# A change to a kernel

A Trainium2 kernel in raw Bass. Each change is traced through the code before it is run; then its result is given, and at the end why.

## The inputs

From the reference program:

~~~python
kernel_name = 'mk_gnn_preln_d2_gnn_r8_7b115a'
~~~

The reference program's inputs, by name, type and shape:

~~~text
x: float32 [12500, 128]
src: int32 [212500]
dst: int32 [212500]
edge_type_8: int32 [212500]
L0_gnn_W_rel: float32 [8, 128, 128]
L0_gnn_W_self: float32 [128, 128]
L0_gnn_b_conv: float32 [128]
L0_gnn_ln1_g: float32 [128]
L0_gnn_ln1_b: float32 [128]
L0_gnn_ln2_g: float32 [128]
L0_gnn_ln2_b: float32 [128]
L0_gnn_W1: float32 [128, 512]
L0_gnn_b1: float32 [512]
L0_gnn_W2: float32 [512, 128]
L0_gnn_b2: float32 [128]
L1_gnn_coeffs_t: float32 [3]
L1_gnn_lin_weight: float32 [3, 128, 128]
L1_gnn_lin_bias: float32 [3, 128]
L1_gnn_att_src: float32 [3, 1, 4, 32]
L1_gnn_att_dst: float32 [3, 1, 4, 32]
~~~

## The kernel

This version passes the check below. Parts that the changes do not touch are left out, as marked.

~~~python
import concourse.bass as bass
import numpy as np
from concourse import mybir
from contextlib import ExitStack
P = 128
N, E, D, R, H = 12500, 212500, 128, 8, 512
HEADS, HC = 4, 32
BLOCKS = -(-N // P)
TAIL_ROWS = N - (BLOCKS - 1) * P
CHUNKS = 16
GROUP = CHUNKS * P
GROUPS = -(-E // GROUP)
# ... lines 13 to 15 left out
WIDE = 14
ROUNDS = BLOCKS // WIDE
TURNS = 2
FIRST_TURN = 2
EARLY = 6
STORES = 4
STORE_W = STORES * R * D
XT = D + HEADS
HD = HC + 1
# ... lines 25 to 42 left out
assert AHEAD - 1 == (MAIN - 3) // SLOTS - LAG and (BLOCKS + SHIFT) % QUAD == 0 and BLOCKS % WIDE == 0 and FIRST_TURN + -(-CHUNKS // TURNS) <= WIDE and EARLY < WIDE - 4 and BLOCKS % BATCH == 0 and GROUPS % SLOTS == 0 and BLOCKS % 2 == 0 and (MAIN - 3) % SLOTS == 0
# ... lines 44 to 54 left out
class Chain:
    def __init__(self, eng, sem, base=0):
        self.eng, self.sem, self.base, self.n = eng, sem, base, 0
    def step(self, ins):
        self.beside(ins)
        self.wait()
    def beside(self, ins):
        self.n += 1
        ins.then_inc(self.sem, 1)
# ... lines 64 to 85 left out
        self.sem = sem
# ... lines 87 to 113 left out
def build(nc, x, src, dst, typ, W_rel, W_self, b_conv, g1, b1n, g2, b2n, W1, b1, W2, b2,
# ... lines 115 to 120 left out
    with ctx:
        sb = lambda name, shape, dt=f32: ctx.enter_context(nc.sbuf_tensor(name, shape, dt))
        pb = lambda name, shape, dt=f32: ctx.enter_context(nc.psum_tensor(name, shape, dt))
        sem = lambda name: ctx.enter_context(nc.semaphore(name))
# ... lines 125 to 170 left out
        A, Y, X = (sb(name, [P, QUAD, D]) for name in ("A", "Y", "X"))
# ... lines 172 to 176 left out
        G = sb("G", [P, SLOTS, CHUNKS, XT])
        onehot = sb("onehot", [P, CHUNKS, P])
        M = sb("M", [P, CHUNKS, HEADS, HD])
# ... lines 180 to 182 left out
        Z = sb("Z", [P, 5, HEADS])
# ... lines 184 to 187 left out
        z = sb("z", [P, CHUNKS, HEADS])
        z2 = sb("z2", [P, CHUNKS, HEADS])
        place = sb("place", [P, 3])
        inv = sb("inv", [P, QUAD, HEADS])
        rel0 = sb("rel0", [P, CHUNKS])
        nkey = sb("nkey", [P, CHUNKS])
        fresh = sb("fresh", [P, CHUNKS])
        low1 = sb("low1", [P, CHUNKS])
        runs = sb("runs", [P, CHUNKS])
        away = sb("away", [P, CHUNKS])
        g_flat = G[:, :, :, :].rearrange("p s a b -> p (s a b)")
        o_flat = onehot[:, :, :].rearrange("p a b -> p (a b)")
        m_flat = M[:, :, :, :].rearrange("p c h k -> p (c h k)")
        edges2 = lambda flat: flat[:, 0:GROUPS * CHUNKS].rearrange("p (g c) -> p g c", c=CHUNKS)
        dst_flat, key_flat = o_flat[0:GROUPS, 0:GROUP], m_flat[0:GROUPS, 0:GROUP]
        dst_raw, src_raw = dst_flat.bitcast(i32), key_flat.bitcast(i32)
        typ_flat = g_flat[0:GROUPS, STORE_W + 4 * D:STORE_W + 4 * D + GROUP]
        typ_raw = typ_flat.bitcast(i32)
        by_chunk = lambda flat, c: flat.rearrange("g (p c) -> g c p", c=CHUNKS)[:, c, :]
        s_flat = agg[:, BLOCKS + 1:, :].rearrange("p b d -> p (b d)")
        linw = s_flat[:, 0:3 * D].rearrange("p (k d) -> p k d", k=3)
        wcomb = s_flat[:, 3 * D:4 * D]
        a8 = s_flat[:, 4 * D:5 * D + 2 * HEADS]
        small = s_flat[:, 5 * D + 2 * HEADS:5 * D + 2 * HEADS + 12]
        linb, atts, acomb, bcomb = small[:, 0:3], small[:, 3:9].rearrange("p (k b) -> p k b", k=2), small[:, 9:11], small[:, 11:12]
        turn = s_flat[:, 5 * D + 24:5 * D + 24 + GROUPS].bitcast(i32)
        xw = g_flat[:, 0:STORE_W].rearrange("p (s n) -> p s n", s=STORES)
        hs = g_flat[:, STORE_W:STORE_W + 2 * D].rearrange("p (s n) -> p s n", s=2)
        hT = g_flat[:, STORE_W + 2 * D:STORE_W + 4 * D].rearrange("p (s n) -> p s n", s=2)
        hid = w_all[:, 0:2 * H].rearrange("p (s n) -> p s n", s=2)
        xt_sbuf = w_all[:, 0:QUAD * XT].rearrange("p (j k) -> p j k", k=XT)
        tT = Y[:, :, :].rearrange("p j d -> p (j d)")
        w_self = w_all[:, R * D:]
        self_row = w_all[:, 0:H].rearrange("p (j d) -> p j d", j=QUAD)
        self_col = w_all[:, H:2 * H]
        agg_flat = agg[:, :, :].rearrange("p b d -> p (b d)")
        S = agg_flat[:, 0:(BLOCKS + 1) * XT].rearrange("p (b k) -> p b k", k=XT)
        w_flat = w_all[:, 0:2 * RUNS * P]
        miss = w_flat[:, 0:RUNS * P].bitcast(bf16).rearrange("p (s j d) -> p s j d", s=2, j=RUNS)
        hit = w_flat[:, RUNS * P:2 * RUNS * P].rearrange("p (j d) -> p j d", j=RUNS)
        prod = w1[:, :].rearrange("p (c q j) -> p c q j", c=CHUNKS, j=RUNS)
        w2_flat = w2[:, :, :].rearrange("p c d -> p (c d)")
        cand = w2_flat[:, 0:256].rearrange("p (j h c) -> p j h c", j=RUNS, h=HEADS)
        in_run = w2_flat[:, 256:384].rearrange("p (s j c) -> p s j c", s=2, j=RUNS)
        off_run = w2_flat[:, 384:512].rearrange("p (s j c) -> p s j c", s=2, j=RUNS)
        keyed = cand[:, :, 0, :]
        compact = m_flat[0:GROUPS, 0:GROUPS]
        e_flat = edge[:, :, :].rearrange("p c q -> p (c q)")
        first4, late, touch, order4 = (e_flat[0:GROUPS, k * QUADS:(k + 1) * QUADS] for k in (0, 1, 2, 4))
        compact4 = e_flat[0:QUADS, 3 * QUADS:4 * QUADS]
        ones = iota1[:, 0:1]
        quad = pb("quad", [P, 2048])
        banks = [quad[:, k * 512:k * 512 + 512] for k in range(4)] + [pb(f"bank{i}", [P, 512])[:, :] for i in range(4, 8)]
        pick_key = banks[5][:, RUNS * 2 * HEADS:RUNS * 2 * HEADS + 2 * CHUNKS].rearrange("p (k c) -> p k c", k=2)
        row_ps = banks[7][:, 0:3 * D].rearrange("p (k d) -> p k d", k=3)
        node_key = banks[7][:, 3 * D:3 * D + 2 * CHUNKS].rearrange("p (k c) -> p k c", k=2)
        rest_key = banks[7][:, 3 * D + 2 * CHUNKS:3 * D + 3 * CHUNKS]
        picks = [onehot[:, :, :], m_flat[:, 0:CHUNKS * P].rearrange("p (a b) -> p a b", b=P)]
        s_const, s_pool, s_load, s_edges, s_weights, s_rows, s_ident = (sem(n) for n in (
# ... lines 247 to 254 stand in the diff
            "h_norm", "h_ready", "hT_ps", "hT_sb", "xw_ps", "xwB_ps", "xwA_sb", "xwB_sb"))
        s_store = [sem(f"s_store{k}") for k in range(STORES)]
        tables_ready = [sem("tables_ready0"), sem("tables_ready1")]
        idx_ready = [sem("idx_ready0"), sem("idx_ready1")]
        gathered = [[sem(f"gathered{k}_{i}") for i in range(SLOTS)] for k in range(2)]
        last_gathered = [sem(f"last_gathered{k}") for k in range(PARTS)]
        oh_ready, agg_done, c_group = (sem(n) for n in ("oh_ready", "agg_done", "c_group"))
        again_free, again_idx, again_gathered = sem("again_free"), sem("again_idx"), sem("again_gathered")
        again_oh, again_done, c_again = sem("again_oh"), sem("again_done"), sem("c_again")
        c_dense = sem("c_dense")
        agg_set, self_rows, self_t, self_sb, self_ps, self_done = (sem(n) for n in (
            "agg_set", "self_rows", "self_t", "self_sb", "self_ps", "self_done"))
        s_xt, s_mid, s_back, mid_ready, dense_over = (sem(n) for n in ("s_xt", "s_mid", "s_back", "mid_ready", "dense_over"))
        (input_done, y_read, norm2_done, norm3_done, affine_done, gelu_done, t_ps, t_sb, up_ps, up_sb,
         down_ps, xt_ps, xt_sb) = (sem(n) for n in (
             "input_done", "y_read", "norm2_done", "norm3_done", "affine_done", "gelu_done", "t_ps", "t_sb",
             "up_ps", "up_sb", "down_ps", "xt_ps", "xt_sb"))
        idx_turned, state_set, c_att, c_list, c_prep = (sem(n) for n in ("idx_turned", "state_set", "c_att", "c_list", "c_prep"))
        groups, listed = Attention(sem, "group"), Attention(sem, "listed")
        rest_free, rest_idx, rest_gathered = sem("rest_free"), sem("rest_idx"), sem("rest_gathered")
        fin_done, s_out, c_fin = sem("fin_done"), sem("s_out"), sem("c_fin")
        DST_BANKS = (3, 6, 4, 5)
        def turns_of(b):
            n = (b - FIRST_TURN) * TURNS
            return [k for k in range(n, n + TURNS) if 0 <= k < CHUNKS]
        dve_stop, pe_stop, sp_stop, pool_stop, act_stop = (Stops(sem(f"{n}_stop")) for n in ("dve", "pe", "sp", "pool", "act"))
        def load_block(eng, g):
            return eng.value_load(plan[0:1, bass.ds(g, 1), 0:1], min_val=0, max_val=BLOCKS - 1)
        def load_count(eng):
            return eng.value_load(count[0:1, 0:1], min_val=1, max_val=GROUPS)
        def load_rest(eng, i):
            ways = eng.value_load(rest[0:1, 2, bass.ds(i, 1)], min_val=1, max_val=BLOCKS * RUNS)
            passes = eng.value_load(rest[0:1, 3, bass.ds(i, 1)], min_val=0, max_val=GROUPS * BLOCKS * RUNS)
            return ways, passes
        def rest_block(i):
            return rest[0:1, 1, bass.ds(i, 1)]
        def load_redo(eng, i):
            return eng.value_load(redo[0:1, bass.ds(i, 1)], min_val=0, max_val=BLOCKS - QUAD)
        def load_late(eng, i):
            return eng.value_load(redo[0:1, bass.ds(i, 1)], min_val=0, max_val=first_of(AHEAD) - QUAD)
        def load_redo_count(eng):
            return eng.value_load(redo_count[0:1, 0:1], min_val=1, max_val=QUADS)
        def load_rest_group(eng, i):
            return eng.value_load(rest[0:1, 0, bass.ds(i, 1)], min_val=0, max_val=GROUPS - 1)
        def load_rows(eng, lo, hi, done):
            eng.dma_start(x_res[:, lo:hi, :], x[lo * P:hi * P, :].rearrange("(b p) d -> p b d", p=P)).then_inc(done, 16)
        def load_x(eng, q):
            lo, hi = q * BATCH, min((q + 1) * BATCH, BLOCKS - 1)
            eng.dma_start(x_res[:, lo:hi, :], x[lo * P:hi * P, :].rearrange("(b p) d -> p b d", p=P)).then_inc(s_x[lo // WIDE], 16)
        block = ctx.enter_context(nc.Block())
        @block.sync
        def _(sp):
            full = (GROUPS - 1) * GROUP
            load_rows(sp, 0, EARLY // 2, s_early)
            sp.dma_start(w_all[:, 0:R * D].rearrange("p (r e) -> p r e", r=R), W_rel.rearrange("r d e -> d r e")).then_inc(s_weights, 16)
            sp.dma_start(w_all[:, R * D:], W_self).then_inc(s_weights, 16)
            sp.dma_start(rows[:, 0, :], b_conv.rearrange("(o d) -> o d", o=1).to_broadcast([P, D])).then_inc(s_rows, 16)
            sp.wait_ge(s_edges_set, 3)
            sp.wait_ge(s_x[0], 16 * (WIDE // BATCH))
            for tile, arr in ((src_raw, src), (typ_raw, typ), (dst_raw, dst)):
# ... lines 315 to 371 left out
        def _(pool):
# ... lines 373 to 389 left out
            g.tensor_scalar(key_flat, src_raw, float(R), None, ALU.mult).then_inc(edges_ready, 1)
            g.tensor_copy(typ_flat, typ_raw).then_inc(edges_ready, 1)
            pool.wait_ge(edges_ready, 2)
            g.tensor_tensor(key_flat, key_flat, typ_flat, ALU.add).then_inc(edges_ready, 1)
            g.tensor_copy(dst_flat, dst_raw).then_inc(edges_ready, 1)
# ... lines 395 to 450 left out
            def att_gather(gr, s, first=False):
                pool.wait_ge(idx_ready[1], gr + 1)
                if not first:
                    pool.wait_ge(groups.msg_ready, (gr - SLOTS) * 3 + 3)
                    pool.wait_ge(groups.tail_ready, gr - SLOTS + 1)
                elif s == MAIN % SLOTS:
                    pool.wait_ge(rest_free, n + 1)
                pool_stop(pool)
                gather(xt_table, s, XT, gathered[1][s])
            for s in range(SLOTS):
                att_gather(s, s, True)
            for i in range(0, (MAIN - SLOTS) // SLOTS):
                for s in range(SLOTS):
                    att_gather(i * SLOTS + s + SLOTS, s)
            for gr in range((MAIN // SLOTS) * SLOTS, MAIN):
                att_gather(gr, gr % SLOTS)
        @block.scalar
        def _(act):
            a = nc.scalar
            load_rows(act, EARLY // 2, EARLY, s_early)
            load_rows(act, EARLY, WIDE - 4, s_x[0])
            load_rows(act, WIDE - 4, WIDE, s_x[0])
            for q in (2, 3):
                load_x(act, q)
            def load_ahead(i, j):
                q = (i + 2) * (WIDE // BATCH) + j // BATCH
                if j % BATCH == 2 and q < BATCHES:
                    if q == BATCHES - 1:
                        act.wait_ge(s_const, 1)
                    load_x(act, q)
                if j == WIDE - 1 and i + 3 == ROUNDS:
                    act.dma_start(x_res[0:TAIL_ROWS, BLOCKS - 1, :], x[(BLOCKS - 1) * P:N, :]).then_inc(s_x[ROUNDS - 1], 16)
            def load_weights(i, j):
                if (i, j) == (1, 0):
                    act.dma_start(w1[:, :], W1).then_inc(s_load, 16)
                if (i, j) == (1, 4):
                    act.dma_start(w2[:, :, :], W2.rearrange("(c p) d -> p c d", p=P)).then_inc(s_load, 16)
                if (i, j) == (1, 6):
                    act.wait_ge(s_const, 2)
                    act.dma_start(linw[:, :, :], lin_w.rearrange("b o i -> o b i")).then_inc(s_load, 16)
                for k, v in enumerate((g1, b1n, b2)):
                    if (i, j) == (2, 4 * k):
                        act.dma_start(rows[:, k + 1, :], v.rearrange("(o d) -> o d", o=1).to_broadcast([P, D])).then_inc(s_load, 16)
                if (i, j) == (3, 0):
                    act.dma_start(coef[:, :], coeffs.rearrange("(o d) -> o d", o=1).to_broadcast([P, 3])).then_inc(s_load, 16)
                with nc.allow_non_contiguous_dma("small columns"):
                    if (i, j) == (3, 4):
                        act.dma_start(cols[:, 0:1], g2.rearrange("(p o) -> p o", o=1)).then_inc(s_load, 16)
                    if (i, j) == (3, 6):
                        act.dma_start(cols[:, 1:2], b2n.rearrange("(p o) -> p o", o=1)).then_inc(s_load, 16)
                    if (i, j) == (4, 0):
                        act.dma_start(b1col[:, :], b1.rearrange("(c p) -> p c", p=P)).then_inc(s_load, 16)
                    if (i, j) == (4, 4):
                        act.dma_start(linb[:, :], lin_b.rearrange("b o -> o b")).then_inc(s_load, 16)
                    if (i, j) == (4, 6):
                        act.dma_start(atts[:, 0, :], att_src.rearrange("b q h c -> (q h c) b")).then_inc(s_load, 16)
                    if (i, j) == (4, 12):
                        act.dma_start(atts[:, 1, :], att_dst.rearrange("b q h c -> (q h c) b")).then_inc(s_load, 16)
            act.sem_inc(xwB_sb, 2)
# ... lines 510 to 519 stand in the diff
            act.wait_ge(s_rows, 16)
            act.wait_ge(early_norm, 1)
# ... lines 522 to 527 stand in the diff
                        act.wait_ge(h_norm, 1)
                    if j == WIDE - 2 and i + 1 < ROUNDS:
                        act.wait_ge(h_norm, i + 2)
                    evict_high(i * WIDE + j, j)
                    load_ahead(i, j)
                    load_weights(i, j)
                    if j == BATCH:
                        a.activation(agg[:, i * WIDE:(i + 1) * WIDE, :], rows[:, 0:1, :].to_broadcast([P, WIDE, D]), ACT.Copy).then_inc(agg_set, 1)
            def first_indices(k, slots):
                for s in slots:
                    a.copy(idx[:, s, :], idx_all[:, s, :]).then_inc(idx_ready[k], 1)
# ... lines 539 to 545 stand in the diff
                group = load_rest_group(act, i)
                act.wait_ge(again_free, free)
                act_stop(act)
                a.copy(idx[:, AGAIN, :], idx_all[:, bass.ds(group, 1), :].rearrange("p a c -> p (a c)")).then_inc(again_idx, 1)
            def load_indices(gr):
                act.wait_ge(gathered[0][seat(gr)], 16 * CHUNKS * (use_of(gr) - 1))
                a.copy(idx[:, seat(gr), :], idx_all[:, gr, :]).then_inc(idx_ready[0], 1)
            act.wait_ge(s_plan, 2)
            n = load_count(act)
            act.wait_ge(gathered[0][AGAIN], 16 * CHUNKS)
            again_index(0, 1)
            for gr in range(SLOTS, 2 * SLOTS - 1):
                load_indices(gr)
            with act.Fori(0, n) as i:
                again_index(i + 1, i + 2)
            act.wait_ge(again_idx, n + 1)
            act_stop(act)
            for gr in range(2 * SLOTS - 1, (LAG + 1) * SLOTS):
                load_indices(gr)
            def row_of(tile, lo, j):
                return tile[:, bass.ds(lo + j, 1), :].rearrange("p a d -> p (a d)")
            def input_norm(n, lo):
                if not isinstance(n, int) or n:
                    act.wait_ge(xt_ps, n)
                act_stop(act)
                for j in range(QUAD):
                    a.activation(Y[:, j, :], row_of(x_res, lo, j), ACT.Relu,
                                 bias=shift_all[:, bass.ds(lo + j, 1)], scale=rstd_all[:, bass.ds(lo + j, 1)]).then_inc(input_done, 1)
            def first_gelu(n):
                act.wait_ge(affine_done, n + 1)
                a.activation(A[:, :, :], A[:, :, :], ACT.Gelu).then_inc(gelu_done, 1)
            def turned(n, k, func):
                act.wait_ge(t_ps, n * 2 + k + 1)
                act_stop(act)
                a.activation(tT, banks[0][:, :], func).then_inc(t_sb, 1)
            def forward(n):
                act.wait_ge(y_read, n + 1)
                turned(n, 0, ACT.Copy)
                if not isinstance(n, int) or n:
                    act.wait_ge(s_xt, n * 16)
                for c in range(H // P):
                    act.wait_ge(up_ps, n * (H // P) + c + 1)
                    a.activation(hid[:, c % 2, :], banks[1 + c % 2][:, :], ACT.Gelu, bias=b1col[:, c:c + 1]).then_inc(up_sb, 1)
            def self_scalar(m, count):
                for j in range(count):
                    a.activation(self_row[:, j, :], row_of(x_res, m * QUAD, j), ACT.Relu,
                                 bias=shift_all[:, bass.ds(m * QUAD + j, 1)], scale=rstd_all[:, bass.ds(m * QUAD + j, 1)]).then_inc(self_rows, 1)
                act.wait_ge(self_t, m + 1)
                a.copy(self_col[:, 0:count * P], banks[0][:, 0:count * P]).then_inc(self_sb, 1)
            def quad_scalar(n, lo, last, own):
                if not last:
                    load_indices(n * SLOTS + (LAG + 1) * SLOTS)
                if own:
                    if not isinstance(n, int) or n:
                        act.wait_ge(s_xt, n * 16)
                    self_scalar(n, QUAD)
                    if last:
                        self_scalar(n + 1, BLOCKS - AHEAD * QUAD)
                input_norm(n, lo)
                if not last:
# ... lines 606 to 623 left out
            def att_scalar(kind, n, k, s):
# ... lines 625 to 632 left out
                act_stop(act)
# ... lines 634 to 636 left out
                act_stop(act)
                for c in range(ACT_FROM, CHUNKS):
                    for hd in range(HEADS):
                        ins = a.activation(M[:, c, hd, 0:HC], G[:, s, c, hd * HC:(hd + 1) * HC], ACT.Copy, scale=M[:, c, hd, HC:HD])
                ins.then_inc(kind.tail_ready, 1)
            def listed_index(i, free):
                group = load_rest_group(act, i)
                act.wait_ge(rest_free, free)
                act_stop(act)
                a.copy(idx[:, MAIN % SLOTS, :], idx_all[:, bass.ds(group, 1), :].rearrange("p a c -> p (a c)")).then_inc(rest_idx, 1)
# ... lines 647 to 657 left out
            act_stop(act)
# ... lines 659 to 669 left out
        def _(dve):
# ... lines 671 to 687 left out
                dve.sem_inc(done, 1)
            def first_stats(c, lo, hi):
                for j in range(lo, hi - 1):
                    block_stats(0, j)
                c.step(v.bn_stats(stats[:, hi - 1, :], x_res[:, hi - 1, :]))
            def first_means(c, lo, hi):
                for j in range(lo, hi - 1):
                    v.bn_aggr(mv[:, j, :], stats[:, j, :])
                c.step(v.bn_aggr(mv[:, hi - 1, :], stats[:, hi - 1, :]))
            rs = wide_rstd[:, :]
            WIDE_STEPS = 3 + 4 + 4 * NEWTON + 2
            FIRST_STEPS = 1 + 2 * (2 + 4 + 4 * NEWTON + 2)
            c = ch
            c.beside(v.memset(wide_rstd[:, :], 0.0))
            dve.wait_ge(s_early, 32)
            dve_stop(dve)
            first_stats(c, 0, EARLY)
            first_means(c, 0, EARLY)
            rsqrt_head(c, 0, EARLY)
            for k in range(NEWTON):
                rsqrt_newton(c, 0, EARLY)
            norm_columns(c, 0, early_norm, 0, EARLY)
            dve.wait_ge(s_x[0], 32)
            dve_stop(dve)
            first_stats(c, EARLY, WIDE)
            def rest_stats(c, j):
                if j < 0:
                    first_means(c, EARLY, WIDE)
                    rsqrt_head(c, EARLY, WIDE)
                else:
                    rsqrt_newton(c, EARLY, WIDE)
                if j == NEWTON - 1:
                    norm_columns(c, 0, h_norm, EARLY, WIDE)
                    assert c.n == FIRST_STEPS, (c.n, FIRST_STEPS)
            def more_stats(i, j):
                base = i * WIDE_STEPS + FIRST_STEPS
                if j < 4:
                    lo, hi = (0, 4, 8, 12, WIDE)[j:j + 2]
                    if j == 0:
                        dve.wait_ge(s_x[i + 1], 16 * (WIDE // BATCH + (1 if i + 2 == ROUNDS else 0)))
                        dve_stop(dve)
                    for k in range(lo, hi - 1):
                        block_stats(i + 1, k)
                    ins = v.bn_stats(stats[:, hi - 1, :], x_res[:, bass.ds((i + 1) * WIDE + hi - 1, 1), :].rearrange("p a d -> p (a d)"))
                    if j == 3:
                        Chain(dve, c_dve, base).beside(ins)
                if j == 4:
                    dve.wait_ge(c_dve, base + 1)
                    dve_stop(dve)
                if j in (4, 5):
                    for k in range((j - 4) * (WIDE // 2), (j - 3) * (WIDE // 2)):
                        ins = v.bn_aggr(mv[:, k, :], stats[:, k, :])
                    Chain(dve, c_dve, base).beside(ins)
                if j == 6:
                    dve.wait_ge(c_dve, base + 3)
                    dve_stop(dve)
                    rsqrt_head(Chain(dve, c_dve, base + 3))
                if j in (7, 8, 9):
                    rsqrt_newton(Chain(dve, c_dve, base + 7 + 4 * (j - 7)))
                if j == 10:
# ... lines 748 to 761 stand in the diff
                v.tensor_copy(xw[:, b % STORES, 0:512], banks[1 + 3 * s][:, :]).then_inc(xwA_sb, 1)
            def low_round(i, j, turns, more, last):
                if not last:
                    turned(i * WIDE + j + 1, 1 - j % 2, turns)
                for k in more:
                    more_stats(i, k)
                evict_low(i * WIDE + j, j % 2)
            turned(0, 0, [])
            rest_stats(c, -1)
            for j in range(NEWTON):
                turned(j + 1, 1 - j % 2, [])
                rest_stats(c, j)
                evict_low(j, j % 2)
            FIRST_MORE = {NEWTON: (0, 1), NEWTON + 1: (2, 3)}
            for j in range(NEWTON, WIDE):
                low_round(0, j, [], FIRST_MORE.get(j, (j - 1,)), False)
            for i in range(1, ROUNDS - 1):
                for j in range(WIDE):
                    low_round(i, j, [], (j,), False)
            for j in range(WIDE):
                low_round(ROUNDS - 1, j, turns_of(j + 1), (), j == WIDE - 1)
            dve.wait_ge(s_pool, 10)
            ch = Chain(dve, c_plan)
            for q in range(CHUNKS // 4):
                dve.wait_ge(dst_ps, q + 1)
                dve_stop(dve)
                ch.beside(v.tensor_copy(dst16[:, :, :].rearrange("p g c -> p c g")[:, 4 * q:4 * q + 4, :],
                                        banks[DST_BANKS[q]][:, 0:4 * GROUPS].rearrange("p (c g) -> p c g", c=4)))
            ch.beside(v.tensor_reduce(spanc[:, 1:2], dst_flat, AX.X, ALU.max))
            ch.beside(v.tensor_reduce(spanc[:, 0:1], dst_flat[:, 0:LAST], AX.X, ALU.min))
            ch.beside(v.tensor_reduce(spanc[:, 4:5], dst_flat[:, LAST:], AX.X, ALU.min))
            ch.step(v.tensor_scalar(spanc[:, 5:6], iotap[0:GROUPS, :], float(GROUPS - 1), float(1 << 20), ALU.is_equal, ALU.mult))
            ch.step(v.tensor_tensor(spanc[:, 4:5], spanc[:, 4:5], spanc[:, 5:6], ALU.add))
            ch.step(v.tensor_tensor(spanc[:, 0:1], spanc[:, 0:1], spanc[:, 4:5], ALU.min))
            ch.step(v.tensor_tensor(spani[:, :], spanc[:, 1:2], spanc[:, 0:1], ALU.subtract))
            ch.step(v.tensor_scalar(spani[:, :], spani[:, :], 7, None, ALU.arith_shift_right))
            ch.step(v.tensor_scalar(spanc[:, 2:3], spani[:, :], 1.0, None, ALU.add))
            dve.sem_inc(s_setdve, 1)
            ch.step(v.tensor_copy(spani[:, :], spanc[:, 0:1]))
            ch.step(v.tensor_scalar(spani[:, :], spani[:, :], 7, None, ALU.arith_shift_right))
            ch.step(v.tensor_copy(spanc[:, 3:4], spani[:, :]))
            dve.wait_ge(s_setpe, 1)
            ch.step(v.tensor_copy(base_all[:, :], banks[1][:, 0:GROUPS]))
            ch.step(v.tensor_copy(turn, base_all[:, :]))
            ch.step(v.tensor_scalar(plan[:, :, 0], turn[0:1, :], 7, None, ALU.arith_shift_right))
            dve.sem_inc(s_plan, 1)
            ch.step(v.tensor_scalar(turn, turn, P - 1, None, ALU.bitwise_and))
            ch.beside(v.tensor_scalar(sel[:, 0, :], turn, iotap[:, :], None, ALU.is_le))
            ch.step(v.tensor_scalar(sel[:, 1, :], turn, iotap[:, :], None, ALU.is_gt))
            ch.step(v.tensor_scalar(pen[:, :, :], sel[:, :, :], 1.0, BIG, ALU.subtract, ALU.mult))
            c = Chain(dve, c_prep)
            step1, step2 = edges2(o_flat), edges2(m_flat)
            by_place = lambda tile: tile.rearrange("p g c -> p c g")
            run_place, dst_place = by_place(run_all[:, :, :]), by_place(dst16[:, :, :])
            fresh_place = o_flat[:, 0:CHUNKS * GROUPS].rearrange("p (c g) -> p c g", g=GROUPS)
            for q in range(CHUNKS // 4):
                lo = max(4 * q, 1)
                piece = banks[DST_BANKS[q]][:, 0:4 * GROUPS].rearrange("p (c g) -> p c g", c=4)
                c.beside(v.tensor_tensor(fresh_place[:, lo:4 * q + 4, :], piece[:, lo - 4 * q:, :], dst_place[:, lo - 1:4 * q + 3, :], ALU.not_equal))
# ... lines 821 to 1194 left out
                dve.sem_inc(rest_free, 1)
            c = Chain(dve, c_att)
            for gr in range(2):
                prepare(groups, c, row_of(nkey_all, gr), row_of(run_all, gr), gr % 2)
            scores(groups, c, 0, 0, (gathered[1][0], 16 * CHUNKS))
            assert c.n == START
            def finish(n, lo, tile, stored):
                f = S[:, bass.ds(lo, QUAD), :].rearrange("p b (h k) -> p b h k", h=HEADS)
                c = Chain(dve, c_fin, n * 3)
                if stored is not None:
                    dve.wait_ge(s_out, stored)
                dve_stop(dve)
                c.step(v.tensor_scalar(inv[:, :, :], f[:, :, :, HC:HD].rearrange("p b h o -> p b (h o)"), 1e-16, None, ALU.add))
                c.step(v.reciprocal(inv[:, :, :], inv[:, :, :]))
                c.step(v.tensor_tensor(tile[:, :, :].rearrange("p b (h k) -> p b h k", h=HEADS), f[:, :, :, 0:HC],
                                       inv[:, :, :].rearrange("p b (h o) -> p b h o", o=1).to_broadcast([P, QUAD, HEADS, HC]), ALU.mult))
                v.tensor_tensor(tile[:, :, :], tile[:, :, :], x_res[:, bass.ds(lo, QUAD), :], ALU.add).then_inc(fin_done, 1)
            def round_of(c, gr, s, k, first, last, landed, done=None):
                nodes(groups, c, gr, gr, first)
                if done is not None:
                    finish(done, first_of(done), A, done * 16 if not isinstance(done, int) or done else None)
                if landed:
                    scores(groups, c, (s + 1) % SLOTS, 1 - k, landed)
                edges(groups, c, gr, s, k, (lambda: merge(groups, c, gr - 1, gr - 1, last, 1 - k)) if last is not None else (lambda: None))
            first = load_block(dve, 0)
            c = at(0)
            round_of(c, 0, 0, 0, first, None, (gathered[1][1], 16 * CHUNKS))
            prepare(groups, c, row_of(nkey_all, 2), row_of(run_all, 2), 0)
            MISSED = STEPS["merge"]
            def four_rounds(i, done):
                last = load_block(dve, i * SLOTS)
                for s in range(SLOTS):
                    gr = i * SLOTS + s + 1
                    c = Chain(dve, c_att, gr * PASS + START - MISSED)
                    first = load_block(dve, gr)
                    round_of(c, gr, (s + 1) % SLOTS, (s + 1) % 2, first, last,
                             (gathered[1][(s + 2) % SLOTS], i * (16 * CHUNKS) + 16 * CHUNKS * (1 + (s + 2) // SLOTS)), done if s == 1 else None)
                    prepare(groups, c, row_of(nkey_all, gr + 2), row_of(run_all, gr + 2), (s + 1) % 2)
                    assert c.n == PASS
                    last = first
            for i in range(0, LAG):
                four_rounds(i, None)
            dve.wait_ge(s_back, 16 * -(-BLOCKS // (2 * WIDE)))
            four_rounds(LAG, 0)
            for i in range(LAG + 1, (MAIN - 3) // SLOTS):
                four_rounds(i, i - LAG)
            for gr in (MAIN - 2, MAIN - 1):
                c = Chain(dve, c_att, gr * PASS + START - MISSED - (STEPS["prep"] if gr == MAIN - 1 else 0))
                last, first = load_block(dve, gr - 1), load_block(dve, gr)
                round_of(c, gr, gr % SLOTS, gr % 2, first, last,
                         (gathered[1][(gr + 1) % SLOTS], 16 * CHUNKS * ((gr + 1) // SLOTS + 1)) if gr + 1 < MAIN else None,
                         AHEAD - 1 if gr == MAIN - 1 else None)
            merge(groups, c, MAIN - 1, MAIN - 1, first, (MAIN - 1) % 2)
            n = load_redo_count(dve)
            with dve.Fori(0, n) as i:
                finish(i + AHEAD, load_late(dve, i + 1), Y, i * 16 + 16 * AHEAD)
            finish(n + AHEAD, first_of(AHEAD), X, None)
        @block.tensor
        def _(pe):
            t = nc.tensor
# ... lines 1255 to 1264 stand in the diff
                                ident[0:GROUPS, 0:GROUPS])
                t.transpose(banks[7 * s][:, 0:P], hs[:, s, :], ident[:, :]).then_inc(hT_ps, 1)
            def products(b, s):
                pe.wait_ge(hT_sb, b + 1)
                pe.wait_ge(xwA_sb, b + 1)
                pe.wait_ge(xwB_sb, b + 1)
                t.matmul(banks[2 + 3 * s][:, :], hT[:, s, :], w_all[:, 512:1024], start=True, stop=True).then_inc(xwB_ps, 1)
                t.matmul(banks[1 + 3 * s][:, :], hT[:, s, :], w_all[:, 0:512], start=True, stop=True).then_inc(xw_ps, 1)
            turn_rows(0, 0, [])
            with pe.Fori(0, ROUNDS - 1) as i:
                for j in range(WIDE):
                    turn_rows(i * WIDE + j + 1, (j + 1) % 2, [])
                    products(i * WIDE + j, j % 2)
# ... lines 1278 to 1284 stand in the diff
                    pe.wait_ge(xwA_sb, BLOCKS + 2)
                    pe.wait_ge(xwB_sb, BLOCKS + 2)
                    pe_stop(pe)
                for c in range(4):
                    ins = t.transpose(banks[DST_BANKS[q]][:, c * GROUPS:(c + 1) * GROUPS], by_chunk(dst_flat, 4 * q + c), ident[0:GROUPS, 0:GROUPS])
                ins.then_inc(dst_ps, 1)
            ng = GROUPS
            pe.wait_ge(xwB_sb, BLOCKS + 2)
            pe.wait_ge(s_pool, 10)
            pe.wait_ge(s_setdve, 1)
            pe_stop(pe)
            t.matmul(banks[1][:, 0:GROUPS], spanc[:, 0:1].to_broadcast([GROUPS, P]), ident[0:GROUPS, 0:GROUPS], start=True, stop=True).then_inc(s_setpe, 1)
            pe.wait_ge(s_setdve, 2)
            t.matmul(banks[2][0:QUADS, 0:1], late, ones[0:ng, :], start=True, stop=True)
            t.transpose(banks[0][0:ng, 0:P], span[:, :], ident[:, :]).then_inc(s_setpe, 1)
            pe.wait_ge(s_setdve, 3)
            t.matmul(banks[0][0:QUADS, 8:9], later[0:QUADS, 0:QUADS], quad_col[:, 0:1], start=True, stop=True)
            t.matmul(banks[0][0:ng, 0:2], later[0:ng, 0:ng], spanc[:, 6:8], start=True, stop=True).then_inc(s_setpe, 1)
            pe.wait_ge(s_setdve, 4)
            for q, col in enumerate((10, 3, 5, 9)):
                t.matmul(banks[1][0:1, q * ng:(q + 1) * ng], spanc[:, col:col + 1], compact, start=True, stop=True)
            t.matmul(banks[2][0:1, 0:1], spanc[:, 6:7], ones[0:ng, :], start=True, stop=True)
            t.matmul(banks[2][0:1, 256:256 + QUADS], quad_col[:, 2:3], compact4, start=True, stop=True)
            t.matmul(banks[2][0:1, 300:301], quad_col[:, 0:1], ones[0:QUADS, :], start=True, stop=True)
            t.matmul(banks[2][:, 128:128 + ng], spanc[:, 4:5].to_broadcast([ng, P]), ident[0:ng, 0:ng], start=True, stop=True).then_inc(s_setpe, 1)
            def add_edges(n, s, k, landed, picked=oh_ready, summed=agg_done):
                pe.wait_ge(picked, n + 1)
                for c in range(CHUNKS):
                    if c % (CHUNKS // len(landed)) == 0:
                        pe.wait_ge(*landed[c * len(landed) // CHUNKS])
                        pe_stop(pe)
                    ins = t.matmul(banks[5 + k][:, 0:D], picks[k][:, c, :], G[:, s, c, 0:D], start=(c == 0), stop=(c == CHUNKS - 1))
                ins.then_inc(summed, 1)
            def add_listed():
                pe.wait_ge(s_plan, 2)
                n = load_count(pe)
                with pe.Fori(0, n) as i:
                    ways, passes = load_rest(pe, i)
                    with pe.Fori(0, ways) as u:
                        add_edges(passes + u, AGAIN, 1, [(again_gathered, i * (16 * CHUNKS) + 16 * CHUNKS)], picked=again_oh, summed=again_done)
            def add_group(g):
                landed = [(gathered[0][seat(g)], use_of(g) * (16 * CHUNKS))]
                if g == MAIN - 1:
                    landed = [(last_gathered[k], 16 * CHUNKS // PARTS) for k in range(PARTS)]
                add_edges(g, seat(g), g % 2, landed)
            for g in range(2):
                add_group(g)
            pe.wait_ge(s_setdve, 5)
            pe_stop(pe)
            t.matmul(banks[4][:, 0:XT + HEADS], wcomb, a8, start=True, stop=True)
            t.matmul(banks[4][:, XT + HEADS:2 * (XT + HEADS)], bcomb[:, 0:1].to_broadcast([P, P]), a8, start=True, stop=True)
            for c in range(H // P):
                ins = t.matmul(banks[4][:, 2 * (XT + HEADS) + c:2 * (XT + HEADS) + c + 1], w1[:, c * P:(c + 1) * P], cols[:, 1:2], start=True, stop=True)
            ins.then_inc(s_setpe, 1)
            pe.wait_ge(s_setdve, 6)
            for g in range(2, SLOTS):
                add_group(g)
            add_listed()
            for g in range(SLOTS, LAG * SLOTS):
                add_group(g)
            def flip(done, count):
                pe.wait_ge(done, count)
                pe_stop(pe)
                for j in range(QUAD):
                    ins = t.transpose(banks[0][:, j * P:(j + 1) * P], A[:, j, :], ident[:, :])
                ins.then_inc(t_ps, 1)
            def up(c):
                t.matmul(banks[1 + c % 2][:, :], w1[:, c * P:(c + 1) * P], tT, start=True, stop=True).then_inc(up_ps, 1)
            def down(n, c):
                pe.wait_ge(up_sb, n * (H // P) + c + 1)
                for j in range(QUAD):
                    ins = t.matmul(banks[3][:, j * D:(j + 1) * D], hid[:, c % 2, j * P:(j + 1) * P], w2[:, c, :],
                                   start=(c == 0 and j == 0), stop=(c == H // P - 1 and j == QUAD - 1))
                return ins
# ... lines 1359 to 1369 left out
            def project(n):
                flip(norm3_done, n * QUAD + QUAD)
                pe.wait_ge(t_sb, n * 2 + 2)
                for j in range(QUAD):
                    ins = t.matmul(banks[4 - j // 2][:, (j % 2) * (XT + HEADS):(j % 2 + 1) * (XT + HEADS)], tT[:, j * P:(j + 1) * P], wx[:, :],
                                   start=True, stop=True)
                ins.then_inc(xt_ps, 1)
            def self_tensor(m, count):
                pe.wait_ge(self_rows, m * QUAD + count)
                pe_stop(pe)
                for j in range(count):
                    ins = t.transpose(banks[0][:, j * P:(j + 1) * P], self_row[:, j, :], ident[:, :])
                ins.then_inc(self_t, 1)
                pe.wait_ge(self_sb, m + 1)
                pe_stop(pe)
                for j in range(count):
                    ins = t.matmul(banks[1][:, j * D:(j + 1) * D], self_col[:, j * P:(j + 1) * P], w_self, start=True, stop=True)
                ins.then_inc(self_ps, 1)
# ... lines 1388 to 1413 left out
            def maxima(kind, n, k):
# ... lines 1415 to 1420 left out
                for j in range(RUNS):
                    for hd in range(HEADS):
                        ins = t.matmul(banks[j][:, hd * P:(hd + 1) * P], top[:, j, hd:hd + 1].to_broadcast([P, P]), ident[:, :],
                                       start=False, stop=(hd == HEADS - 1))
                ins.then_inc(kind.max_ps, 1)
            def turn_miss(kind, n, k):
                for j in range(RUNS):
                    ins = t.transpose(banks[4][:, j * 64:j * 64 + 64].bitcast(bf16), miss[:, k, j, :], ident4[:, 0, :])
                ins.then_inc(kind.hit_ps, 1)
            def to_slots(kind, n):
# ... lines 1431 to 1433 left out
                for j in range(RUNS):
                    ins = t.matmul(banks[5][:, j * 2 * HEADS:(j + 1) * 2 * HEADS], hit[:, j, :], Z[:, 1:3, :].rearrange("p a h -> p (a h)"), start=True, stop=True)
                ins.then_inc(kind.node_ps, 1)
            def sums(kind, n):
# ... lines 1438 to 1440 left out
                for c in range(CHUNKS):
# ... lines 1442 to 1447 left out
                    ins = t.matmul(banks[6][:, 0:XT], onehot[:, c, :], M[:, c, :, :].rearrange("p h k -> p (h k)"), start=(c == 0), stop=(c == CHUNKS - 1))
                ins.then_inc(kind.sum_ps, 1)
# ... lines 1450 to 1491 left out
~~~

## The check

Each version is built for the chip and then run in the instruction-level simulator with its race detector on. The run must end, and the outputs must be finite and agree with the reference within bounds. A version can fail by a data race, a semaphore race, a deadlock, NaN or inf, wrong values, a read of memory that it has not written, or a refusal by the build. The simulator fills memory that was never written with NaN and refuses most reads of bytes that still belong to an earlier tile. The race detector takes semaphore waits and drains, with what follows from them, as order. Queue order serves between TensorE's matmuls and transposes, except in the row-tile case below; on another engine it does not order a compute instruction's write after an earlier compute instruction's read, whatever the distance. It also counts as data races, when nothing orders them, two engines on one PSUM bank and 32-partition quadrant, reads included; two matmuls from different row tiles of one tiling mode into one bank and quadrant; and two Pool instructions in which different Q7 cores both read or both write the same 16 partitions, the cores being counted from each operand's start partition. A wait on an engine's compute instruction covers its earlier compute instructions. Most reads of SBUF or PSUM bytes last written under another tensor's name are refused, padding included.

## Change 1, to the kernel above

~~~diff
--- before.py
+++ after.py
@@ -247,8 +247,8 @@
             "s_const", "s_pool", "s_load", "s_edges", "s_weights", "s_rows", "s_ident"))
         s_x = [sem(f"s_x{k}") for k in range(ROUNDS)]
         s_early, early_norm = sem("s_early"), sem("early_norm")
-        dst_ps = sem("dst_ps")
-        edges_ready, idx_set = sem("edges_ready"), sem("idx_set")
+        dst_ps, idx_turns = sem("dst_ps"), sem("idx_turns")
+        edges_ready = sem("edges_ready")
         s_edges_set, s_setpe, s_setdve, s_plan = (sem(n) for n in ("s_edges_set", "s_setpe", "s_setdve", "s_plan"))
         c_dve, c_plan = sem("c_dve"), sem("c_plan")
         h_norm, h_ready, hT_ps, hT_sb, xw_ps, xwB_ps, xwA_sb, xwB_sb = (sem(n) for n in (
@@ -510,10 +510,17 @@
             def norm(b, s):
                 a.activation(hs[:, s, :], x_res[:, bass.ds(b, 1), :].rearrange("p a d -> p (a d)"), ACT.Relu,
                              bias=shift_all[:, bass.ds(b, 1)], scale=rstd_all[:, bass.ds(b, 1)]).then_inc(h_ready, 1)
+            def turned_rows(b, s):
+                act.wait_ge(hT_ps, b + 1)
+                if b >= 2:
+                    act.wait_ge(xw_ps, b - 1)
+                act_stop(act)
+                a.copy(hT[:, s, :], banks[7 * s][:, 0:P]).then_inc(hT_sb, 1)
             def evict_high(b, j):
                 s = j % 2
-                act.wait_ge(hT_ps, b + 1)
                 norm(b + 2, s)
+                if b + 1 < BLOCKS:
+                    turned_rows(b + 1, 1 - s)
                 act.wait_ge(xwB_ps, b + 1)
                 act.wait_ge(s_store[b % STORES], b // STORES * 16 + 16)
                 a.copy(xw[:, b % STORES, 512:R * D], banks[2 + 3 * s][:, :]).then_inc(xwB_sb, 1)
@@ -522,6 +529,7 @@
             act.wait_ge(s_const, 4)
             for s in range(2):
                 norm(s, s)
+            turned_rows(0, 0)
             for i in range(ROUNDS):
                 for j in range(WIDE):
                     if (i, j) == (0, EARLY - 2):
@@ -539,7 +547,7 @@
             def next_indices(k, gr, s, done):
                 act.wait_ge(gathered[k][s], done)
                 a.copy(idx[:, s, :], idx_all[:, bass.ds(gr + SLOTS, 1), :].rearrange("p a c -> p (a c)")).then_inc(idx_ready[k], 1)
-            act.wait_ge(idx_set, 1)
+            act.wait_ge(idx_turns, CHUNKS // TURNS)
             act.wait_ge(s_const, 5)
             first_indices(0, range(SLOTS))
             def again_index(i, free):
@@ -748,14 +756,14 @@
                     norm_columns(Chain(dve, c_dve, base + 7 + 4 * NEWTON), i + 1, h_norm)
             dve.sem_inc(xwA_sb, 2)
             def turned(b, s, turns):
-                dve.wait_ge(hT_ps, b + 1)
+                if not turns:
+                    return
+                dve.wait_ge(hT_sb, b + 1)
                 dve_stop(dve)
                 for n, k in enumerate(turns):
                     piece = banks[7 * s][:, P + n * GROUPS:P + (n + 1) * GROUPS]
                     ins = v.tensor_copy(idx_all[:, 0:GROUPS, :].rearrange("p g c -> p c g")[:, k, :], piece)
-                    if k == CHUNKS - 1:
-                        ins.then_inc(idx_set, 1)
-                v.tensor_copy(hT[:, s, :], banks[7 * s][:, 0:P]).then_inc(hT_sb, 1)
+                ins.then_inc(idx_turns, 1)
             def evict_low(b, s):
                 dve.wait_ge(xw_ps, b + 1)
                 dve.wait_ge(s_store[b % STORES], b // STORES * 16 + 16)
@@ -1255,10 +1263,13 @@
             pe.wait_ge(s_ident, 2)
             pe.wait_ge(s_weights, 32)
             pe_stop(pe)
-            def turn_rows(b, s, turns):
+            def turn_rows(b, s, turns, turned_before=0):
                 pe.wait_ge(h_ready, b + 1)
                 if turns:
                     pe.wait_ge(edges_ready, 4)
+                if turned_before:
+                    pe.wait_ge(idx_turns, turned_before)
+                if turns or turned_before:
                     pe_stop(pe)
                 for n, k in enumerate(turns):
                     t.transpose(banks[7 * s][:, P + n * GROUPS:P + (n + 1) * GROUPS], by_chunk(key_flat, k),
@@ -1278,7 +1289,7 @@
             for j in range(WIDE):
                 b = (ROUNDS - 1) * WIDE + j
                 if j + 1 < WIDE:
-                    turn_rows(b + 1, (j + 1) % 2, turns_of(j + 1))
+                    turn_rows(b + 1, (j + 1) % 2, turns_of(j + 1), min(max(j - FIRST_TURN, 0), CHUNKS // TURNS))
                 products(b, j % 2)
             for q in range(CHUNKS // 4):
                 if q == 2:
~~~

### Trace

1. The diff, hunk by hunk.
- Hunk 1: semaphore `idx_set` is replaced by `idx_turns`.
- Hunk 2: new ScalarE `turned_rows(b, s)` copies `banks[7 * s][:, 0:P]` to `hT[:, s, :]`, waits on `hT_ps` and `xw_ps`, increments `hT_sb`. `evict_high` loses its leading `act.wait_ge(hT_ps, b + 1)` and calls `turned_rows(b + 1, 1 - s)` after `norm`.
- Hunk 3: `turned_rows(0, 0)` before the ScalarE loop.
- Hunk 4: ScalarE waits `idx_turns >= 8` instead of `idx_set >= 1`.
- Hunk 5: VectorE `turned` no longer copies `hT`; it returns when `turns` is empty, otherwise waits `hT_sb` and increments `idx_turns`.
- Hunks 6 and 7: `turn_rows` gains `turned_before`, a wait on `idx_turns` in the last round.

2. Constants. BLOCKS = 98, WIDE = 14, ROUNDS = 7, GROUPS = ceil(212500/2048) = 104. `turns_of(j + 1)` is non-empty for j = 1..8, giving chunks (0,1) to (14,15), on blocks 86..93. Bank columns used reach 128 + 2·104 = 336 of 512. `idx_turns` ends at 8 = `CHUNKS // TURNS`, the value hunk 4 waits for.

3. Operands of the new copy. ScalarE reads fp32 PSUM and writes fp32 SBUF through the same `g_flat` view that VectorE wrote. The Trainium skill, "PSUM — Partial Sum Buffer", lists ScalarE as a PSUM reader. Columns 0:P are written by `t.transpose(banks[7 * s][:, 0:P], hs[:, s, :], ...)`, which increments `hT_ps`, and `act.wait_ge(hT_ps, b + 1)` precedes the read.

4. Removed wait: can `norm(b + 2, s)` overwrite `hs[:, s, :]` while TensorE still transposes block b from it? The ScalarE stream is norm(0), norm(1), turned_rows(0), then per b: norm(b+2), turned_rows(b+1), the `xw` copy. For b = 0, turned_rows(0) has waited `hT_ps >= 1` before norm(2). For b = 50, turned_rows(50) in evict_high(49) has waited `hT_ps >= 51`. For b = 97, turned_rows(97) has waited for 98. The same wait value stands one call earlier, so `hs` stays covered.

5. `hT[:, s, :]` overwritten while products(b−2) reads it? In `products`, the `xw_ps` matmul is the second reader, and products(m) brings `xw_ps` to m+1. `act.wait_ge(xw_ps, b - 1)` is products(b−2) complete, which covers the earlier `xwB_ps` matmul as well. For b = 2 it waits 1; for b = 97 it waits 96. Blocks 0 and 1 are first writes. The reader waits `hT_sb >= b + 1`, one increment per block, 98 in all.

6. Bank 7s reuse by TensorE. The stream is turn_rows(b+1), products(b), turn_rows(b+2). products(b) waits `hT_sb >= b + 1`, so ScalarE's read of block b is complete before turn_rows(b+2) writes the same bank. turn_rows(b+2) also waits `h_ready >= b + 3`.

7. ScalarE and VectorE on one bank. VectorE `turned(b)` now waits `hT_sb >= b + 1`, so it reads after ScalarE's copy, which itself followed `hT_ps >= b + 1`; that increment sits on the last transpose of turn_rows(b) and covers the key transposes. ScalarE's next read of that bank, turned_rows(b+2), follows TensorE's write for b+2, which step 8 tests.

8. VectorE's read of block b against TensorE's write for b+2. `hT_sb` no longer covers VectorE. Block 84+j+1 brings `idx_turns` to j for j = 1..8. TensorE at j reuses the bank of j−2, needing `idx_turns >= j - 2`; `min(max(j - 2, 0), 8)` gives 0,0,0,1,2,...,8 at j = 10, and 8 at j = 11, 12. At j = 3 (block 88, bank 0) it waits 1, block 86's read. At j = 10 (block 95, bank 7) it waits 8, block 93's read. The counts match. Later `DST_BANKS` are 3, 6, 4, 5, and later writes to banks 0 and 7 follow the j = 10 wait.

9. Deadlock? TensorE's turn_rows(b+1) needs norm(b+1), issued in evict_high(b−1) before turned_rows(b). turned_rows(b+1) needs turn_rows(b+1) and products(b−1); products(b−1) needs `hT_sb >= b`, from turned_rows(b−1), already issued. With the initial `sem_inc(..., 2)`, products(b) needs evictions of b−2. In the last round VectorE's turned(b+1) needs turned_rows(b+1), which precedes that call's `s_store` wait; the earlier `s_store` waits need stores of blocks up to b−5, whose evictions VectorE has passed. TensorE's `idx_turns` wait at j needs turned(83+j), reached after evict_low(81+j). No cycle appears. The store code is left out.

10. `idx_all` readers. `first_indices` waits `idx_turns >= 8`, the increment on the copy of chunk 15, the same instruction that carried `idx_set`. Only VectorE increments it. Whether an omitted line names `idx_set` cannot be seen.

11. Removed from VectorE with the empty `turned`: `dve.wait_ge(hT_ps, b + 1)` and `dve_stop(dve)`, plus the `hT_sb` increment. Did `hT_ps` order a VectorE write after another engine's read? `evict_low` has its own `xw_ps` and `s_store` waits. `norm_columns` writes columns of round i+1, which no ScalarE `norm` reads before `h_norm >= i + 2`. For the first round, rest_stats writes columns 6..13 while ScalarE reads 0..5, disjoint bytes.

12. Same-engine order on VectorE in `more_stats`. `stats` written at j = 0 of round i+1 were read by `bn_aggr` at j = 4, 5 of round i; `dve.wait_ge(c_dve, base + 3)` at j = 6 covers them. `mv` rewritten at j = 4 follows `dve.wait_ge(c_dve, base + 1)`, on a later VectorE instruction than `norm_columns`, covering its reads. `rsqrt_head` follows the base + 3 wait. In round 0, `first_means(c, EARLY, WIDE)` follows the `c.step` ending `first_stats`, and `more_stats(0, 0)` rewrites `stats` after the stepped `bn_aggr` of `first_means`. The removed wait was on TensorE transposes and gave cover over VectorE only through older events such as `h_norm` and `xwA_sb`. Every copy into `xw` still follows `s_store`.

13. Same-engine order on ScalarE. The `hT` write for b+2 follows `xw_ps`, which follows products(b), which waited on the earlier write's `hT_sb`. `hs`, `hT`, `xw` and `typ_flat` occupy disjoint ranges of `g_flat`: xw 0..4095, hs 4096..4351, hT 4352..4607, typ from 4608.

14. Waits inside `pe.Fori` are unchanged, with `turned_before=0`, so neither new branch is emitted there. In ScalarE b is a Python integer, so `if b >= 2` and `if b + 1 < BLOCKS` evaluate at build. `act_stop` is now called 98 more times and `pe_stop` at j = 9..12; the `Stops` class is left out.

15. Weighing. Each moved access has a wait with a matching count, and no cycle was found. The riskiest new access is TensorE's write into bank 7s after VectorE's key read, closed by `pe.wait_ge(idx_turns, turned_before)`, with `dve.wait_ge(hT_sb, b + 1)` keeping the two readers apart. The residual doubt lies in the omitted `Stops` and `norm_columns` code. The forecast is a pass.

Verdict before the run: it passes the check (chance of passing: 80 in 100).

### Result

The version passed the check. It also gave the right result on a Trainium2 chip.

## Why change 1 passed

A near version failed with a data race:

~~~text
PsumBankConflict: PSUM bank conflict (core 0): PE WRITE(quad) and the earlier DVE READ(quad) both use PSUM bank 0, partitions 0-31, and nothing orders them: the earlier instruction is DVE instruction #446 and engine PE is only synchronized with DVE instructions through #444.
Prior Instruction I-17341 : DVE TensorCopy out=[dt.int32@idx_all_set+13:[[1728, 128], [16, 104]]] in=[dt.float32@quad_set+232:[[2048, 128], [1, 104]]]  update:S[idx_turns]++1
[cut]
~~~

From that version to this one:

~~~diff
--- before.py
+++ after.py
@@ -249,5 +249,5 @@
         s_early, early_norm = sem("s_early"), sem("early_norm")
         dst_ps, idx_turns = sem("dst_ps"), sem("idx_turns")
-        edges_ready, idx_set = sem("edges_ready"), sem("idx_set")
+        edges_ready = sem("edges_ready")
         s_edges_set, s_setpe, s_setdve, s_plan = (sem(n) for n in ("s_edges_set", "s_setpe", "s_setdve", "s_plan"))
         c_dve, c_plan = sem("c_dve"), sem("c_plan")
@@ -548,5 +548,5 @@
                 act.wait_ge(gathered[k][s], done)
                 a.copy(idx[:, s, :], idx_all[:, bass.ds(gr + SLOTS, 1), :].rearrange("p a c -> p (a c)")).then_inc(idx_ready[k], 1)
-            act.wait_ge(idx_set, 1)
+            act.wait_ge(idx_turns, CHUNKS // TURNS)
             act.wait_ge(s_const, 5)
             first_indices(0, range(SLOTS))
@@ -764,8 +764,5 @@
                     piece = banks[7 * s][:, P + n * GROUPS:P + (n + 1) * GROUPS]
                     ins = v.tensor_copy(idx_all[:, 0:GROUPS, :].rearrange("p g c -> p c g")[:, k, :], piece)
-                    if k == CHUNKS - 1:
-                        ins.then_inc(idx_set, 1)
-                    elif n == len(turns) - 1:
-                        ins.then_inc(idx_turns, 1)
+                ins.then_inc(idx_turns, 1)
             def evict_low(b, s):
                 dve.wait_ge(xw_ps, b + 1)
@@ -1267,10 +1264,11 @@
             pe.wait_ge(s_weights, 32)
             pe_stop(pe)
-            def turn_rows(b, s, turns):
+            def turn_rows(b, s, turns, turned_before=0):
                 pe.wait_ge(h_ready, b + 1)
                 if turns:
                     pe.wait_ge(edges_ready, 4)
-                    if turns[0] >= 2 * TURNS:
-                        pe.wait_ge(idx_turns, turns[0] // TURNS - 1)
+                if turned_before:
+                    pe.wait_ge(idx_turns, turned_before)
+                if turns or turned_before:
                     pe_stop(pe)
                 for n, k in enumerate(turns):
@@ -1292,5 +1290,5 @@
                 b = (ROUNDS - 1) * WIDE + j
                 if j + 1 < WIDE:
-                    turn_rows(b + 1, (j + 1) % 2, turns_of(j + 1))
+                    turn_rows(b + 1, (j + 1) % 2, turns_of(j + 1), min(max(j - FIRST_TURN, 0), CHUNKS // TURNS))
                 products(b, j % 2)
             for q in range(CHUNKS // 4):
~~~

The weak place is TensorE reusing `banks[7 * s]` two blocks after VectorE copied key chunks out of it. Before the change, VectorE's `hT` copy followed those copies and raised `hT_sb`, which `products` waits on. `hT_sb` now comes from ScalarE, so `pe.wait_ge(idx_turns, turned_before)` carries that order.

The rule comes from the message and agrees with the Trainium skill, "PSUM — Partial Sum Buffer": two engines on one bank and quadrant must be ordered, even at disjoint columns.

The near version waited only inside `if turns:`, and `turns_of(j + 1)` is empty from j = 9. I-17341 writes `idx_all_set+13` from `quad_set+232` (128 + 104): chunk 13, block 92, bank 0. The printed message does not name the TensorE write. It is likely the `hs` transpose of block 94 at j = 9. DVE #444 is likely evict_low(90), which products(92) waits on through `xwA_sb >= 93`.

This version passes `min(max(j - FIRST_TURN, 0), CHUNKS // TURNS)`, which is 7 at j = 9 and is met by chunk 13's copy. At j = 10 it is 8, reachable because `ins.then_inc(idx_turns, 1)` now also sits on chunk 15. The near version left that bank 7 reuse without a wait too (read from the code: the printed part of the message does not show it).

The trace in hindsight. The forecast was right. Step 8 decided it: it counted `turned_before` against `idx_turns` at j = 3 and j = 10, and its sequence gives 7 at j = 9, the trip where the near version likely failed. Step 9 rested on left-out store code for "stores of blocks up to b−5". Steps 11 and 12 rested on the bodies of `norm_columns`, `rsqrt_head` and `block_stats`, which are not printed. The passing run settles step 10's doubt about a leftover `idx_set` and step 14's doubt about the extra `Stops` calls.

To carry over. When a PSUM evacuation moves to another engine, check whether its semaphore also covered other reads of that bank by the old engine. Count the replacement wait on every trip that rewrites the bank, including the trips just after those reads stop.
